# A change to a kernel

A Trainium2 kernel in raw Bass. Each change is traced through the code before it is run; then its result is given, and at the end why.

## The inputs

From the reference program:

~~~python
kernel_name = 'mk_gnn_preln_d4_gnn_r16_a83d61'
~~~

The reference program's inputs, by name, type and shape:

~~~text
x: float32 [3125, 128]
src: int32 [50000]
dst: int32 [50000]
edge_weight: float32 [50000]
L0_gnn_W0: float32 [128, 64]
L0_gnn_b0: float32 [64]
L0_gnn_W1: float32 [128, 64]
L0_gnn_b1: float32 [64]
L0_gnn_fc0: float32 [64, 1]
L0_gnn_bf0: float32 [1]
L0_gnn_fc1: float32 [64, 1]
L0_gnn_bf1: float32 [1]
L1_gnn_W_lin: float32 [128, 128]
L1_gnn_b_lin: float32 [128]
L1_gnn_W_att: float32 [256, 4]
L1_gnn_b_att: float32 [4]
L2_gnn_Wq1: float32 [128, 512]
L2_gnn_bq1: float32 [512]
L2_gnn_Wk1: float32 [128, 512]
L2_gnn_bk1: float32 [512]
L2_gnn_Wv1: float32 [128, 512]
L2_gnn_bv1: float32 [512]
L2_gnn_Ws1: float32 [128, 512]
L2_gnn_bs1: float32 [512]
L2_gnn_Wq2: float32 [512, 256]
L2_gnn_bq2: float32 [256]
L2_gnn_Wk2: float32 [512, 256]
L2_gnn_bk2: float32 [256]
L2_gnn_Wv2: float32 [512, 256]
L2_gnn_bv2: float32 [256]
L2_gnn_Ws2: float32 [512, 128]
L2_gnn_bs2: float32 [128]
L3_gnn_ln_gamma: float32 [128]
L3_gnn_ln_beta: float32 [128]
L3_gnn_W: float32 [128, 256]
L3_gnn_b: float32 [128]
~~~

## The kernel

This version passes the check below. Parts that the changes do not touch are left out, as marked.

~~~python
import concourse.bass as bass
from concourse import mybir
from contextlib import ExitStack
class Steps:
    def __init__(self, eng, sem, i, per, first=0):
        self.eng, self.sem, self.start, self.per, self.n = eng, sem, i * per + first, per, 0
    def did(self, ins):
        self.n += 1
        ins.then_inc(self.sem, 1)
    def link(self, ins):
        self.did(ins)
        self.eng.wait_ge(self.sem, self.start + self.n)
    def end(self):
        assert self.n == self.per, (self.n, self.per)
def gnn_stack(nc, a, out):
    f32, bf16, i32 = mybir.dt.float32, mybir.dt.bfloat16, mybir.dt.int32
    ALU, ACT, AX = mybir.AluOpType, mybir.ActivationFunctionType, mybir.AxisListType.X
    ds = bass.ds
    x_in, src_in, dst_in, w_in = a["x"], a["src"], a["dst"], a["edge_weight"]
    P, F = 128, 128
    N, E = x_in.shape[0], src_in.shape[0]
    NB = -(-N // P)
    NFULL = N // P
    NREST = N - NFULL * P
    NP = NB * P
# ... lines 26 to 37 left out
    CB = 5
    CH = NB // CB
    CN = CB * P
    BIG = float(2.0 ** 120)
    NG = J // HU
# ... lines 43 to 46 left out
    with ctx:
        def sb(name, shape, dt=f32):
            return ctx.enter_context(nc.sbuf_tensor(name, shape, dt))
# ... lines 50 to 74 left out
        ident = sb("ident", [P, P])
# ... lines 76 to 80 left out
        def view(base, at, shape, dt=f32):
# ... lines 82 to 93 left out
        def carve(at, shape, dt=f32):
            return view(work, at, shape, dt)
        accf = acc[:, :, :].rearrange("p a b -> p (a b)")
# ... lines 97 to 105 left out
        zero_b = carve(9664, [512], bf16)
# ... lines 107 to 109 left out
        ohTq = carve(4480, [2, HU * P], bf16)
        ohw = carve(4480, [4, 512])
# ... lines 112 to 117 stand in the diff
        ohhi1 = carve(5120, [2, HU * 26])
        pick1 = carve(5568, [HU * 104])
# ... lines 120 to 125 left out
        earlier = carve(7296, [2, HU * P], bf16)
# ... lines 127 to 188 left out
        hs = carve(0, [CB, F])
        xc = carve(640, [CB, F])
        sq = carve(1280, [CB, F])
        hT = carve(1920, [CN])
        vs = carve(2560, [CB, F])
        h_all, hn_all, msg_all = (accf[:, n * NP:(n + 1) * NP].rearrange("p (b f) -> p b f", f=F) for n in range(3))
        bst = view(accf, 3 * NP, [NB, 6])
        mean_var = view(accf, 3 * NP + 160, [NB, 2])
        dev, inv, shift = (accf[:, 3 * NP + 224 + 32 * n:3 * NP + 224 + 32 * n + NB] for n in range(3))
        st = sb("st", [P, 64])
        ps = ctx.enter_context(nc.psum_tensor("ps", [P, 8, 512], f32))
        psf = ps[:, :, :].rearrange("p a b -> p (a b)")
        psum_blocks = psf[:, 0:NP].rearrange("p (b f) -> p b f", f=P)
        node1 = sb("node1", [P, NB, 16])
# ... lines 203 to 206 left out
        rest = view(accf, 12000, [NB, 4])
        pE = sb("pE", [P, 2, HU, 4])
        zE = sb("zE", [P, 2, HU, 4])
        aS = sb("aS", [P, 2 * HU, 4])
        xl = bigf[:, 0:NP].rearrange("p (b f) -> p b f", f=F)
# ... lines 212 to 219 stand in the diff
        bl2 = rec_s_words[:, 0:896]
        flags = rec_s_words[:, 896:896 + 12 * NB].rearrange("p (b f) -> p b f", f=12)
        bv_part = carve(6528, [512], bf16)
        wlin = h2T[:, 384:512]
# ... lines 224 to 229 stand in the diff
        ws1 = sb("ws1", [P, 512])
        qk_rows = sb("qk_rows", [P, 4, 129])
        bq1T = sb("bq1T", [P, 4])
# ... lines 233 to 236 left out
        w3 = h2T[:, 1440:1696]
        wqT = carve(4608, [4, P])
        wkT = view(h2T, 1696, [4, 129])
        qk_w = wq1
        wq2 = [view(wq1, 0, [2, 256]), view(bigf, 3 * NP + CB * 512, [2, 256])]
# ... lines 242 to 245 left out
        rows3 = sb("rows3", [P, 4, 128])
# ... lines 247 to 272 left out
        s_wT = sem("weights_transposed")
        s_wTe = sem("weights_transposed_copied")
        NWT = 38
# ... lines 276 to 284 stand in the diff
            return t[ds(i * CN, CN), :].rearrange("(b p) f -> p b f", p=P)
        made = {}
        def ph(name):
            if name not in made:
                made[name] = sem(name)
            return made[name]
        rounds = {n: r for r, n in enumerate(("L0h1", "L0h2", "L1C", "L2A", "L2D", "L2F", "L3"))}
        rel_rounds = {n: r for r, n in enumerate(("L1", "L1C", "L2A", "L2D"))}
        EARLIER = {"L0h2": 1, "L3": 2, "L2D": 1}
        SHARED = {"L0h1": "sum", "L0h2": "sum", "L3": "sum", "L2A": "dot", "L2D": "dot"}
        RING = {"L0h2": 0, "L1C": 1, "L2A": 2, "L2C": 3, "L2D": 4, "L2F": 5}
# ... lines 296 to 307 stand in the diff
        FREE = {"n2": 1, "n2b": 2, "n3": 3}
        ROOTD = float(F) ** -0.5
# ... lines 310 to 320 left out
        def sig(name, what):
            return ph(SHARED.get(name, name) + what)
        def credit(eng, name, what, n):
            if name not in EARLIER:
                eng.sem_inc(sig(name, what), n)
# ... lines 326 to 356 left out
        def _(sp):
            sp.wait_ge(s_pad, 1)
            for to, edges, loaded in ((kI, src_in, ph("sources_loaded")), (oI, dst_in, s_key), (wF, w_in, s_key)):
                sp.dma_start(to[:, 0:JM], edges[0:P * JM].rearrange("(p j) -> p j", j=JM)).then_inc(loaded, 16)
                sp.dma_start(to[0:EP, JM:JE], edges[P * JM:E].rearrange("(p j) -> p j", j=HU)).then_inc(loaded, 16)
# ... lines 362 to 366 left out
            def key_rows(o):
                sp.wait_ge(ph("keyT_written"), 16 * o + 16)
                with sp.Fori(0, NG // 2) as i:
                    for s in (0, 1):
                        sp.wait_ge(ph("key_rows_used"), o * NG + i * 2 + s + 1)
                        at = ds(i * 2 * HU + s * HU, HU)
                        sp.dma_start(loB[:, s, :], loT_dram[o][at, :].rearrange("t e -> (t e)").partition_broadcast(P)).then_inc(s_rowsB[s], 16)
# ... lines 374 to 404 left out
            with sp.Fori(0, CH) as i:
                sp.wait_ge(ph("n0_evac"), i + 2)
                sp.dma_start(table_rows(t_v0, i), vs).then_inc(ph("node_rows"), 16)
                sp.wait_ge(ph("node_rows"), ROWS["n0"] + i * 16 + 16)
# ... lines 409 to 532 left out
        def _(pool):
# ... lines 534 to 549 left out
            def scatter(o):
                def slots(i, h, free):
# ... lines 552 to 557 left out
                    at = slice(h * HU, (h + 1) * HU)
# ... lines 559 to 669 left out
        def _(dve):
            V = nc.vector
            flow = Steps(dve, ph("flow"), 0, 0)
# ... lines 673 to 742 left out
            def rows_of_edges(o):
# ... lines 744 to 754 left out
                def mask(i, s):
                    g = o * NG + i * 2 + s
                    dve.wait_ge(ph("compared"), g + 1)
                    V.tensor_tensor(earlier[:, s, :].rearrange("p (k e) -> p k e", e=P), psf[:, s * 1024:s * 1024 + HU * P].rearrange("p (k e) -> p k e", e=P),
                                    lower.unsqueeze(1).to_broadcast([P, HU, P]), ALU.mult).then_inc(ph("masked"), 1)
                def then(i, s):
# ... lines 761 to 775 left out
                    V.scalar_tensor_tensor(rowI[o][:, ds(i * 2 * HU + s * HU, HU)], low_, float(TP), high_, ALU.mult, ALU.add).then_inc(ph("rows_ready"), 1)
# ... lines 777 to 796 left out
            def layer_norm(s, xin, root_ready, to=hs):
                s.link(V.tensor_reduce(st[:, 0:CB], xin, AX, ALU.add))
                s.link(V.tensor_scalar(st[:, 8:8 + CB], st[:, 0:CB], 1.0 / F, None, ALU.mult))
                s.link(V.tensor_tensor(xc, xin, st[:, 8:8 + CB].unsqueeze(2).to_broadcast([P, CB, F]), ALU.subtract))
                s.link(V.tensor_tensor(sq, xc, xc, ALU.mult))
                s.link(V.tensor_reduce(st[:, 16:16 + CB], sq, AX, ALU.add))
                s.link(V.tensor_scalar(st[:, 24:24 + CB], st[:, 16:16 + CB], 1.0 / F, 1e-5, ALU.mult, ALU.add))
                root_ready()
                s.link(V.reciprocal(st[:, 40:40 + CB], st[:, 32:32 + CB]))
                s.link(V.tensor_tensor(to, xc, st[:, 40:40 + CB].unsqueeze(2).to_broadcast([P, CB, F]), ALU.mult))
# ... lines 807 to 809 left out
            def sweep_one_hots(name, o, weighted):
                def half(i, h):
                    dve.wait_ge(sig(name, "_product"), nth(name, i, h) + 1)
                    s = h % 2
                    at = slice(s * HU, (s + 1) * HU)
                    if weighted:
                        one_hots(ohm[:, at, :], o, i, h).then_inc(sig(name, "_plain"), 1)
                        dve.wait_ge(sig(name, "_plain"), nth(name, i, h) + 1)
                        w = rec[o][:, tiles_of(i, h), 2:3].to_broadcast([P, HU, P])
                        V.tensor_tensor(oh[:, at, :], ohm[:, at, :], w, ALU.mult).then_inc(sig(name, "_onehot"), 1)
                    else:
                        one_hots(oh[:, at, :], o, i, h).then_inc(sig(name, "_onehot"), 1)
# ... lines 822 to 833 left out
            dve.sem_inc(ph("node_turned"), 1)
            with dve.Fori(0, CH) as i:
                s = Steps(dve, ph("node_dve"), i, NLN, DONE["n0"])
                dve.wait_ge(ph("node_turned"), TURNED["n0"] + i + 1)
                layer_norm(s, x[:, ds(i * CB, CB), :], lambda: dve.wait_ge(ph("node_root"), ROOTS["n0"] + i + 1))
# ... lines 839 to 849 left out
            dve.wait_ge(ph("node_rows"), ROWS["n0"] + 16 * CH)
# ... lines 851 to 855 left out
            V.memset(zero_b, 0.0).then_inc(ph("sums_zero"), 1)
            sweep_one_hots("L0h1", 0, True)
            dve.wait_ge(ph("closed"), CLOSED["L0h1"])
# ... lines 859 to 861 left out
            def encode(hop, agg, dg):
# ... lines 863 to 868 left out
                link(V.reciprocal(r, t))
                link(V.tensor_tensor(r, r, m, ALU.mult))
                link(V.tensor_tensor(y, agg, bc(r, 64), ALU.mult))
                link(V.tensor_tensor(y, y, brow[:, 0:1, hop * 64:hop * 64 + 64].to_broadcast([P, NB, 64]), ALU.add))
                link(V.tensor_tensor(q, y, brow[:, 1:2, hop * 64:hop * 64 + 64].to_broadcast([P, NB, 64]), ALU.mult))
# ... lines 874 to 880 left out
            dve.wait_ge(s_w0, 128)
            encode(0, acc[:, :, 0:64], acc[:, :, 128])
# ... lines 883 to 888 stand in the diff
            bv_all, bv_now, bv_out = bv4[:, :, :].rearrange("p h f -> p (h f)"), bv_part[0:12, :], bv12[:, :, :].rearrange("p h f -> p (h f)")
            for n in range(3):
# ... lines 891 to 893 left out
                if n == 0:
                    link(V.tensor_scalar(bv_out, bv_now, third[:, 0:1], None, ALU.mult))
# ... lines 896 to 915 stand in the diff
                    lk_(V.tensor_copy(parts[n], value))
                    if n < 2:
                        lk_(V.tensor_tensor(value, value, parts[n], ALU.subtract))
            for table, values in ((node12, node1[:, :, 12:16]), (node11, node1[:, :, 0:4])):
# ... lines 920 to 925 left out
            def scores_first(i, h):
# ... lines 927 to 934 left out
                V.tensor_tensor(hi, bc(dhiF[:, tiles_of(i, h)], NB),
                                bval[:, 0:NB].unsqueeze(1).to_broadcast([P, HU, NB]), ALU.is_equal).then_inc(ph("L1_high"), 1)
# ... lines 937 to 1055 left out
            link(V.memset(zero_b, 0.0))
# ... lines 1057 to 1059 left out
            link(V.tensor_tensor(xl, xl, bc(tmN[:, :], F), ALU.mult))
            link(V.tensor_tensor(x[:, :, :], x[:, :, :], xl, ALU.add))
            ahead(dve, messages_first, messages)
            dve.wait_ge(ph("closed"), CLOSED["L1C"])
            link(V.tensor_tensor(x[:, :, :], x[:, :, :], psum_blocks, ALU.add))
# ... lines 1065 to 1085 stand in the diff
                    V.tensor_tensor(big[:, i * CB + b, :].rearrange("p (h f) -> p h f", f=F), ps[:, 2 + b, :].rearrange("p (h f) -> p h f", f=F),
                                    qk_rows[:, :, 0:F], ALU.add).then_inc(ph("n2_evac"), 1)
                V.tensor_tensor(node1[:, i * CB:(i + 1) * CB, 0:4], ps[:, 7, 0:CB * 4].rearrange("p (b f) -> p b f", f=4),
                                qk_rows[:, :, F].unsqueeze(1).to_broadcast([P, CB, 4]), ALU.add).then_inc(ph("n2_evac"), 1)
            statistics("n2")
# ... lines 1091 to 1093 left out
            link(V.tensor_copy(rest, node1[:, :, 0:4]))
# ... lines 1095 to 1143 left out
            def first_head(i, h, k):
# ... lines 1145 to 1149 left out
                V.tensor_tensor(ohw[:, k % 4:k % 4 + 2, 0:P], ohm[:, s * HU + k:s * HU + k + 2, :],
                                relw[:, s, k:k + 2, 1:2].to_broadcast([P, 2, P]), ALU.mult).then_inc(ph("L2C_onehot"), 1)
            def values_l2c(i, h, nxt):
# ... lines 1153 to 1155 left out
                def add(k):
                    dve.wait_ge(ph("L2C_product"), m * HU + k + 1 + 4)
                    part = acc[:, ds(blocks[k], 1), :]
                    V.tensor_tensor(part, part, ps[:, k % 4, :].unsqueeze(1), ALU.add).then_inc(ph("L2C_added"), 1)
# ... lines 1160 to 1242 left out
            dve.sem_inc(ph("scored"), 1)
            softmax(2, 1, 2, False)
# ... lines 1245 to 1251 stand in the diff
                m = half_no(i, h)
                dve.wait_ge(ph("L2F_product"), m + 1)
# ... lines 1254 to 1268 left out
            dve.wait_ge(ph("closed"), CLOSED["L2F"])
            link(V.tensor_tensor(x[:, :, :], x[:, :, :], psum_blocks, ALU.add))
            dve.sem_inc(ph("node_turned"), 1)
# ... lines 1272 to 1274 left out
            for i in range(CH):
                part = slice(i * CB, (i + 1) * CB)
                dve.wait_ge(ph("node_normed"), NORMED["n3b"] + (i + 1) * CB)
# ... lines 1278 to 1283 left out
            for i in range(CH):
                part = slice(i * CB, (i + 1) * CB)
                dve.wait_ge(ph("node_mm"), MM["n3"] + i + 1)
# ... lines 1287 to 1293 left out
            dve.wait_ge(ph("closed"), CLOSED["L3"])
            dve.sem_inc(ph("node_turned"), 1)
            for i in range(CH):
                part = slice(i * CB, (i + 1) * CB)
                V.tensor_tensor(acc[:, part, 0:F], psum_blocks[:, part, :], bc(sums[:, part, 3], F), ALU.mult).then_inc(ph("node_dve"), 1)
            for i in range(CH):
                part, at = slice(i * CB, (i + 1) * CB), 1024 + 2048 * (i % 2)
                dve.wait_ge(ph("node_mm"), MM["n4"] + i + 1)
                V.tensor_tensor(x[:, part, :], x[:, part, :], psf[:, at:at + CN].rearrange("p (b f) -> p b f", f=F),
                                ALU.add).then_inc(ph("node_dve"), 1)
        @block.scalar
        def _(act):
            A = nc.scalar
            act.sem_inc(ph("counts_kept"), 2)
            def keep_counts(o):
                act.wait_ge(ph("keyT_turned"), o + 1)
                A.activation(loTs[0:JQ, :, :].rearrange("p q e -> p (q e)"), ps[0:JQ, 7, :], ACT.Copy).then_inc(ph("keyT_copied"), 1)
                with act.Fori(0, NG // 2) as i:
                    for s in (0, 1):
                        act.wait_ge(ph("counted"), o * NG + i * 2 + s + 3)
                        A.activation(counts[:, :, ds(i * 2 * HU + s * HU, HU)],
                                     ps[:, 4 + s, 0:HU * NB].rearrange("p (k b) -> p b k", b=NB), ACT.Copy).then_inc(ph("counts_kept"), 1)
            def high_bases(o):
                act.wait_ge(ph("sort_steps"), SORTED["bases"] + o * 4)
                with act.Fori(0, NG // 2) as i:
                    for s in (0, 1):
                        act.wait_ge(ph("found"), o * NG + i * 2 + s + 1)
                        A.activation(base_hi[:, s, :].rearrange("p (k b) -> p k b", b=NB), bases_of(i, s),
                                     ACT.Copy).then_inc(ph("base_high"), 1)
            keep_counts(0)
            high_bases(0)
            act.sem_inc(ph("node_mm"), 1)
            act.sem_inc(ph("node_stored"), 1)
            with act.Fori(0, CH) as i:
                act.wait_ge(ph("node_dve"), DONE["n0"] + i * NLN + VAR)
                A.activation(st[:, 32:32 + CB], st[:, 24:24 + CB], ACT.Sqrt).then_inc(ph("node_root"), 1)
                act.wait_ge(ph("node_turned"), TURNED["n0"] + i + 2)
                act.wait_ge(ph("node_mm"), MM["n0"] + i + 1)
                A.activation(hT, psf[:, 0:CN], ACT.Copy).then_inc(ph("node_hT"), 1)
                act.wait_ge(ph("node_mm"), MM["n0"] + i + 2)
                act.wait_ge(ph("node_stored"), STORED["n0"] + i + 1)
                A.activation(vs.rearrange("p b f -> p (b f)"), psf[:, 1024:1024 + CN], ACT.Copy).then_inc(ph("n0_evac"), 1)
# ... lines 1336 to 1339 left out
            A.activation(relTs[0:TQ, :, :].rearrange("p q e -> p (q e)"), ps[0:TQ, 7, :], ACT.Copy).then_inc(s_rele, 1)
            act.wait_ge(s_relp, 2)
            A.activation(dloTs[0:TQ, :, :].rearrange("p q e -> p (q e)"), ps[0:TQ, 6, :], ACT.Copy).then_inc(s_rele, 1)
            act.wait_ge(s_w0, 128)
            for hop in (0, 1):
                act.wait_ge(ph("l0e_sum"), hop + 1)
                A.activation(l0_small[:, 4, 0:NB], l0_small[:, 3, 0:NB], ACT.Sigmoid,
                             bias=bf_b[:, hop:hop + 1]).then_inc(ph("l0e_gate"), 1)
            act.wait_ge(s_wt, NWT * 16)
            act.wait_ge(s_wT, 1)
# ... lines 1350 to 1355 stand in the diff
            A.activation(qk_w[:, 0:384].rearrange("p (h f) -> p h f", f=F), three[:, :, 0:F], ACT.Copy)
            A.activation(qk_w[:, 384:512], ps[:, 6, 0:F], ACT.Copy)
# ... lines 1358 to 1373 stand in the diff
                act.wait_ge(ph("sm_ends_turned"), n + 1)
                A.activation(rows[0:H, 0, 0:TQ], ps[0:H, 5, 0:TQ], ACT.Copy)
                A.activation(rows[0:H, 1, 0:TQ], ps[0:H, 5, P:P + TQ], ACT.Copy).then_inc(ph("sm_ends_copied"), 1)
# ... lines 1377 to 1379 left out
                if not show:
                    for h in range(H):
                        act.wait_ge(ph("sm_returned"), (0, 0, 4)[n] + h + 1)
                        A.activation(alpha[:, :, h].rearrange("p (r q) -> p q r", q=4),
                                     ps[:, h, 0:T].rearrange("p (q r) -> p q r", q=4), ACT.Copy, scale=factor).then_inc(ph("sm_back"), 1)
# ... lines 1385 to 1387 left out
            A.activation(relTs[0:TQ, :, :].rearrange("p q e -> p (q e)"), ps[0:TQ, 7, :], ACT.Copy).then_inc(s_rele, 1)
            def exp_l1c(i, h):
# ... lines 1390 to 1402 stand in the diff
                act.wait_ge(ph("node_turned"), TURNED["n2"] + i + 2)
                A.activation(h2T[:, i * CN:(i + 1) * CN], psf[:, 0:CN], ACT.Copy).then_inc(ph("node_hT"), 1)
            root("n2")
            norm("n2", 0, h_all, ACT.Relu, x)
            for i in range(CH):
                if i + 1 < CH:
                    norm("n2", i + 1, h_all, ACT.Relu, x)
# ... lines 1410 to 1423 left out
            def weigh_heads(i, h):
# ... lines 1425 to 1428 left out
                for k in range(HU):
                    act.wait_ge(ph("L2C_product"), m * HU + k + 1)
                    for hd in (0,) * (k >= HU - 2) + (1, 2) + (3,) * (k in BY_ACT):
                        ins = A.activation(ohw[:, k % 4, hd * P:(hd + 1) * P], ohm[:, s * HU + k, :], ACT.Copy,
                                           scale=relw[:, s, k, 1 + hd:2 + hd])
                    ins.then_inc(ph("L2C_scaled"), 1)
            each_half(act, weigh_heads)
            def keep_flags(i):
                act.wait_ge(ph("n2b_fl"), i + 1)
                A.activation(flT[0:12, i % 2, :], psf[0:12, 1024:1024 + CN], ACT.Copy).then_inc(ph("n2b_flT"), 1)
            act.wait_ge(ph("kept"), KEPT["L2C"])
            keep_flags(0)
            for i in range(CH):
                for h in range(4):
                    act.wait_ge(ph("n2b_o"), i * 4 + h + 1)
                    at = 2048 - 1024 * (h % 2)
                    A.activation(acc[:, i * CB:(i + 1) * CB, h * P:(h + 1) * P], psf[:, at:at + CN].rearrange("p (b f) -> p b f", f=P),
                                 ACT.Relu, bias=bs1T[:, h:h + 1]).then_inc(ph("n2b_h1"), 1)
# ... lines 1447 to 1449 left out
            def late_in(i, n):
                act.wait_ge(ph("late_evac"), i * 2 + n + 1)
                A.activation(late_h[:, n, :].unsqueeze(1), acc[:, ds(i * 2 + n, 1), :], ACT.Copy).then_inc(ph("late_in"), 1)
# ... lines 1453 to 1459 left out
            A.activation(sums[:, :, 0], deg[1][:, :], ACT.Sqrt).then_inc(ph("deg_root"), 1)
            def scale_l2f(i, h):
# ... lines 1462 to 1465 left out
                for k in range(HU):
                    act.wait_ge(ph("L2F_taken"), m * HU + k + 1)
                    A.activation(mixed[:, k % 4, :], ring256[:, h * HU + k, 0:F], ACT.Copy,
                                 scale=relw[:, s, k, 1:2]).then_inc(ph("L2F_scaled"), 1)
# ... lines 1470 to 1476 left out
            for i in range(CH):
                act.wait_ge(ph("node_turned"), TURNED["n3"] + i + 2)
                A.activation(h2T[:, i * CN:(i + 1) * CN], psf[:, 0:CN], ACT.Copy).then_inc(ph("node_hT"), 1)
            for i in range(CH):
                act.wait_ge(ph("node_turned"), TURNED["n4"] + i + 2)
                A.activation(h2T[:, i * CN:(i + 1) * CN], psf[:, 2048 * (i % 2):2048 * (i % 2) + CN], ACT.Copy).then_inc(ph("node_hT"), 1)
        @block.tensor
        def _(pe):
# ... lines 1485 to 1505 left out
            def find(o):
                def compare(i, s):
# ... lines 1508 to 1510 left out
                    for k in range(HU):
                        at = s * 1024 + k * P
# ... lines 1513 to 1515 left out
                def add_up(i, s):
# ... lines 1517 to 1520 left out
                    for k in range(HU):
                        to = ps[:, 4 + s, k * NB:(k + 1) * NB]
                        tile, part = slice(k * P, (k + 1) * P), slice(k * NB, (k + 1) * NB)
                        M.matmul(to, ohTl[:, s, tile], base_hi[:, s, part], start=True, stop=False)
                        M.matmul(to, ohTl[:, s, tile], base_lo[:, s, part], start=False, stop=False)
                        last = M.matmul(to, earlier[:, s, tile], ohhi[:, s, part], start=False, stop=True)
                    last.then_inc(ph("found"), 1)
                end = NG // 2 - 1
# ... lines 1529 to 1531 left out
                with pe.Fori(0, end) as i:
                    add_up(i, 1)
                    compare(i + 1, 0)
                    add_up(i + 1, 0)
                    compare(i + 1, 1)
# ... lines 1537 to 1543 stand in the diff
                return last
            def sweep_sums(name, o, width, degrees=False):
                product = sig(name, "_product")
                credit(pe, name, "_product", 2)
                banks = 8 if degrees else 7
                open_sums(banks, True)
# ... lines 1550 to 1565 left out
                open_sums(banks, False).then_inc(ph("closed"), 1)
# ... lines 1567 to 1575 left out
            with pe.Fori(0, CH) as i:
                pe.wait_ge(ph("node_dve"), DONE["n0"] + i * NLN + NLN)
                for b in range(CB):
                    last = M.transpose(psf[:, b * P:(b + 1) * P], hs[:, b, :], ident[:, :])
                last.then_inc(ph("node_turned"), 1)
                pe.wait_ge(ph("node_hT"), HT["n0"] + i + 1)
# ... lines 1582 to 1585 left out
                last.then_inc(ph("node_mm"), 1)
# ... lines 1587 to 1589 left out
            def rel_transpose(v, bank):
                for q in range(4):
                    last = M.transpose(ps[0:TQ, bank, q * P:(q + 1) * P], v[:, q * TQ:(q + 1) * TQ], ident[:, :])
# ... lines 1593 to 1597 left out
            rel_transpose(dloF, 6)
            pe.wait_ge(s_rele, 2)
            pe.wait_ge(ph("sums_zero"), 1)
# ... lines 1601 to 1610 stand in the diff
                                    start=True, stop=True)
                return last
            def by_nodes(at, pairs):
                for c, w in ((0, 512), (512, CN - 512)):
                    for n, (wt, mv) in enumerate(pairs):
                        last = M.matmul(psf[:, at + c:at + c + w], wt, mv(c, w), start=n == 0, stop=n == len(pairs) - 1)
                return last
            pe.wait_ge(s_wt, NWT * 16)
            pe.wait_ge(ph("node_turned"), TURNED["n1"] + 1)
            for h in range(4):
                M.transpose(ps[:, 7, h * P:(h + 1) * P], wq1[:, h * P:(h + 1) * P], ident[:, :])
# ... lines 1622 to 1648 stand in the diff
                s = h % 2
                m = half_no(i, h)
# ... lines 1651 to 1653 left out
                for k in range(HU):
                    bank, at = 2 * s + k // 4, (k % 4) * 104
                    for c in range(3):
                        M.matmul(ps[:, bank, at:at + 100].rearrange("p (b f) -> p b f", f=4), ohTd[:, s, k * P:(k + 1) * P],
                                 node12[:, :, c, :], start=c == 0, stop=c == 2)
                    for c in range(3):
                        last = M.matmul(ps[:, bank, at + 100:at + 104].rearrange("p (b c f) -> p b c f", b=1, c=1), ohTr[:, s, k * P:(k + 1) * P],
                                        node11[:, ds(blocks[k], 1), c:c + 1, :], start=c == 0, stop=c == 2)
# ... lines 1662 to 1664 left out
            def softmax(n, H, show):
# ... lines 1666 to 1675 left out
                M.transpose(ps[0:H, 5, P:P + TQ], keyR[0:TQ, XR - 1:XR].to_broadcast([TQ, H]), ident[0:TQ, 0:TQ]).then_inc(ph("sm_ends_turned"), 1)
                for part in (0, 1):
                    pe.wait_ge(ph("sm_local"), 2 * n + part + 1)
                    M.transpose(ps[0:H, 5, 2 * P:2 * P + TQ], tot[0:TQ, 0:H, XR - 1], ident[0:TQ, 0:TQ])
                    M.transpose(ps[0:H, 5, 3 * P:3 * P + TQ], tot[0:TQ, 0:H, 0], ident[0:TQ, 0:TQ]).then_inc(ph("sm_row_ends"), 1)
                    pe.wait_ge(ph("sm_carry"), 2 * n + part + 1)
                    M.transpose(ps[0:TQ, 6, 0:H], rows[0:H, 10, 0:TQ], ident[0:H, 0:H])
                    M.transpose(ps[0:TQ, 6, 8:8 + H], rows[0:H, 11, 0:TQ], ident[0:H, 0:H]).then_inc(ph("sm_carried"), 1)
# ... lines 1684 to 1704 left out
            for what in ("_product", "_looked"):
                pe.sem_inc(ph("L1C" + what), 2)
# ... lines 1707 to 1722 left out
            open_sums(7, False).then_inc(ph("closed"), 1)
            pe.wait_ge(ph("kept"), KEPT["L1C"])
            def turn_h(stage, i, h):
                pe.wait_ge(ph("node_normed"), NORMED[stage] + (i + 1) * CB)
                if i:
                    pe.wait_ge(ph("node_hT"), HT[stage] + i)
                for b in range(CB):
                    last = M.transpose(psf[:, b * P:(b + 1) * P], h[:, i * CB + b, :], ident[:, :])
                last.then_inc(ph("node_turned"), 1)
            turn_h("n2", 0, h_all)
            for i in range(CH):
                pe.wait_ge(ph("node_hT"), HT["n2"] + i + 1)
# ... lines 1735 to 1738 left out
                for b in range(CB):
                    nodes = h2T[:, i * CN + b * P:i * CN + (b + 1) * P]
                    M.matmul(ps[:, 7, b * 4:(b + 1) * 4], nodes, qk_b[:, :], start=True, stop=True)
                    M.matmul(ps[:, 2 + b, :], nodes, qk_w[:, :], start=True, stop=True).then_inc(ph("n2_qk"), 1)
            pe.wait_ge(ph("stage_free"), FREE["n2"])
# ... lines 1744 to 1831 left out
            with pe.Fori(0, G - 1) as i:
# ... lines 1833 to 1840 left out
            softmax(2, 2, False)
            pe.wait_ge(ph("sums_zero"), 3)
# ... lines 1843 to 1849 stand in the diff
                pe.wait_ge(ph("L2F_onehot"), m + 1)
                for k in range(HU):
                    pe.wait_ge(ph("L2F_mixed"), m * HU + k + 1)
                    M.matmul(psum_blocks[:, ds(blocks[k], 1), :], ohv[:, (h % 2) * HU + k, :], mixed[:, k % 4, :].unsqueeze(1),
                             start=False, stop=False).then_inc(ph("L2F_taken"), 1)
# ... lines 1855 to 1861 stand in the diff
                pe.wait_ge(ph("node_hT"), HT["n3b"] + i + 1)
                if i:
                    pe.wait_ge(ph("n3_rows"), CH + i)
                by_block(w3T[:, 0, :], h2T[:, i * CN:(i + 1) * CN]).then_inc(ph("node_mm"), 1)
            pe.wait_ge(ph("sums_zero"), 4)
            sweep_sums("L3", 1, F)
            def turn_sums(i):
                pe.wait_ge(ph("node_dve"), DONE["n4"] + (2 if i == 0 else CH))
                if i >= 2:
                    pe.wait_ge(ph("node_hT"), HT["n4"] + i - 1)
                for b in range(CB):
                    at = 2048 * (i % 2) + b * P
                    last = M.transpose(psf[:, at:at + P], acc[:, i * CB + b, 0:F], ident[:, :])
                last.then_inc(ph("node_turned"), 1)
            def times_w3(i):
                pe.wait_ge(ph("node_hT"), HT["n4"] + i + 1)
                if i >= 2:
                    pe.wait_ge(ph("node_dve"), DONE["n4"] + CH + i - 1)
                for b in range(CB):
                    at = 1024 + 2048 * (i % 2) + b * P
                    last = M.matmul(psf[:, at:at + P], h2T[:, i * CN + b * P:i * CN + (b + 1) * P], w3T[:, 1, :], start=True, stop=True)
                last.then_inc(ph("node_mm"), 1)
# ... lines 1884 to 1904 left out
~~~

## The check

Each version is built for the chip and then run in the instruction-level simulator with its race detector on. The run must end, and the outputs must be finite and agree with the reference within bounds. A version can fail by a data race, a semaphore race, a deadlock, NaN or inf, wrong values, a read of memory that it has not written, or a refusal by the build. The simulator fills memory that was never written with NaN and refuses most reads of bytes that still belong to an earlier tile.

## Change 1, to the kernel above

~~~diff
--- before.py
+++ after.py
@@ -112,6 +112,7 @@
         prod = carve(5504, [4, 512])
         ohv = carve(8192, [2 * HU, P])
         mixed = carve(10240, [4, P])
+        zero_f = carve(10752, [512], bf16)
         ohTr = carve(0, [2, HU * P], bf16)
         ohTd = carve(2048, [2, HU * P], bf16)
         dloB = carve(4096, [2, HU * P], bf16)
@@ -212,8 +213,8 @@
         q2 = bigf[:, 0:2 * NP].rearrange("p (b f) -> p b f", f=256)
         s2 = bigf[:, 2 * NP:3 * NP].rearrange("p (b f) -> p b f", f=F)
         kv = bigf[:, 3 * NP:3 * NP + CB * 512].rearrange("p (b f) -> p b f", f=512)
-        xlT = carve(3200, [CN])
-        qT = carve(3840, [2, CN])
+        hT_all = accf[:, NP:2 * NP]
+        wlinT = carve(5120, [P])
         flT = carve(5120, [2, CN], bf16)
         wk2 = carve(7552, [4, 256])
         rec_s_words = rec[0][:, :, :].rearrange("p t w -> p (t w)")
@@ -224,6 +225,7 @@
         watt = sb("watt", [P, 8])
         blinT = sb("blinT", [P, 1])
         battb = sb("battb", [P, 4])
+        att_rows = sb("att_rows", [P, 8])
         wq1 = sb("wq1", [P, 512])
         wk1 = h2T[:, 928:1440]
         wv1 = sb("wv1", [P, 512])
@@ -276,9 +278,8 @@
         block = ctx.enter_context(nc.Block())
         NLN = 9
         VAR = 6
-        N1 = NLN + 3
         DONE, at_ = {}, 0
-        for stage, per in (("n0", NLN), ("n1", N1), ("n4", 2)):
+        for stage, per in (("n0", NLN), ("n4", 2)):
             DONE[stage] = at_
             at_ += CH * per
         def table_rows(t, i):
@@ -296,12 +297,14 @@
         CLOSED = {"L0h1": 1, "L0h2": 2, "L1C": 3, "L2F": 4, "L3": 5}
         KEPT = {"L0h1": 1, "L1C": 2, "L2C": 3}
         SCORED = {"L1": 1, "L2A": 2, "L2D": 3}
-        TURNED = {"n0": 0, "n1": CH + 1, "n2": 2 * (CH + 1), "n3": 3 * (CH + 1), "n4": 4 * (CH + 1)}
-        ROOTS = {"n0": 0, "n1": CH, "n2": 2 * CH, "n3": 2 * CH + 1}
-        NORMED = {"n2": 0, "n3": NB, "n3b": 2 * NB}
-        VARS = {"n2": 0, "n3": 1, "n3b": 2}
-        HT = {"n0": 0, "n1": CH, "n2": 2 * CH, "n3b": 3 * CH, "n4": 4 * CH}
-        MM = {"n0": 0, "n1": CH + 1, "n3": 2 * CH + 1, "n4": 3 * CH + 1}
+        BANKS = [range(b, min(b + 4, NB)) for b in range(0, NB, 4)]
+        NBK = len(BANKS)
+        TURNED = {"n0": 0, "n1": CH + 1, "n2": CH + NBK + 2, "n3": 2 * CH + NBK + 3, "n4": 3 * CH + NBK + 4}
+        ROOTS = {"n0": 0, "statistics": CH}
+        NORMED = {"n1": 0, "n2": NB, "n3": 2 * NB, "n3b": 3 * NB}
+        VARS = {"n1": 0, "n2": 1, "n3": 2, "n3b": 3}
+        HT = {"n0": 0, "n1": CH, "n2": CH + NBK, "n3b": 2 * CH + NBK, "n4": 3 * CH + NBK}
+        MM = {"n0": 0, "n1": CH + 1, "n3": CH + NBK + 1, "n4": 2 * CH + NBK + 1}
         STORED = {"n0": 0, "n2": CH + 1, "n2b": 2 * CH + 2, "late": 3 * CH + 3, "n3": 3 * CH + 3 + G}
         FILLED = {"n2": 0, "n2b": CH, "late": 2 * CH, "n3": 2 * CH + G}
         ROWS = {"n0": 0, "n2": 16 * CH, "n2b": 32 * CH, "n3": 48 * CH}
@@ -883,6 +886,21 @@
             sweep_one_hots("L0h2", 0, True)
             dve.wait_ge(ph("closed"), CLOSED["L0h2"])
             encode(1, psum_blocks[:, :, 0:64], psum_blocks[:, :, 64])
+            def statistics(stage, wait=None):
+                for b in range(NB):
+                    if wait is not None:
+                        dve.wait_ge(ph("node_normed"), wait + b + 1)
+                    flow.did(V.bn_stats(bst[:, b, :], (x if wait is None else h_all)[:, b, :]))
+                dve.wait_ge(ph("flow"), flow.start + flow.n)
+                for b in range(NB):
+                    flow.did(V.bn_aggr(mean_var[:, b, :], bst[:, b, :]))
+                dve.wait_ge(ph("flow"), flow.start + flow.n)
+                link(V.tensor_scalar(dev, mean_var[:, :, 1], 1e-5, None, ALU.add))
+                dve.sem_inc(ph("node_stats"), 1)
+                dve.wait_ge(ph("node_root"), ROOTS["statistics"] + VARS[stage] + 1)
+                link(V.reciprocal(inv, dev))
+                link(V.scalar_tensor_tensor(shift, mean_var[:, :, 0], -1.0, inv, ALU.mult, ALU.mult))
+                dve.sem_inc(ph("node_stats"), 1)
             dve.wait_ge(s_wt, NWT * 16)
             for n in range(3):
                 link(V.tensor_reduce(third[:, n:n + 1], ident[0:12, 4 * n:4 * n + 4], AX, ALU.add))
@@ -896,20 +914,18 @@
                 else:
                     link(V.scalar_tensor_tensor(bv_out, bv_now, third[:, n:n + 1], bv_out, ALU.mult, ALU.add))
             dve.sem_inc(ph("node_turned"), 1)
-            with dve.Fori(0, CH) as i:
-                s = Steps(dve, ph("node_dve"), i, N1, DONE["n1"])
-                dve.wait_ge(ph("node_turned"), TURNED["n1"] + i + 1)
-                layer_norm(s, x[:, ds(i * CB, CB), :], lambda: dve.wait_ge(ph("node_root"), ROOTS["n1"] + i + 1))
-                s.link(V.tensor_scalar(hs, hs, 0.0, None, ALU.max))
-                dve.wait_ge(ph("node_mm"), MM["n1"] + i + 1)
-                s.link(V.tensor_tensor(xl[:, ds(i * CB, CB), :], psf[:, 1024:1024 + CN].rearrange("p (b f) -> p b f", f=F),
-                                       rows3[:, 3:4, :].to_broadcast([P, CB, F]), ALU.add))
-                dve.wait_ge(ph("n1_att"), i + 1)
-                pa = psf[:, 3072:3072 + CB * 8].rearrange("p (b f) -> p b f", f=8)
-                s.link(V.tensor_tensor(node1[:, ds(i * CB, CB), 0:4], pa[:, :, 0:4],
-                                       battb[:, :].unsqueeze(1).to_broadcast([P, CB, 4]), ALU.add))
-                s.link(V.tensor_copy(node1[:, ds(i * CB, CB), 12:16], pa[:, :, 4:8]))
-                s.end()
+            statistics("n1")
+            dve.wait_ge(s_wTe, 2)
+            link(V.tensor_tensor(att_rows[:, 0:4], att_rows[:, 0:4], battb[:, :], ALU.add))
+            scores_of = ps[:, 7, 0:NB * 8].rearrange("p (b f) -> p b f", f=8)
+            for n, bank in enumerate(BANKS):
+                part = slice(bank[0], bank[-1] + 1)
+                dve.wait_ge(ph("node_mm"), MM["n1"] + n + 1)
+                link(V.tensor_tensor(xl[:, part, :], psum_blocks[:, part, :], rows3[:, 3:4, :].to_broadcast([P, len(bank), F]), ALU.add))
+            link(V.tensor_tensor(node1[:, :, 0:4], scores_of[:, :, 0:4],
+                                 att_rows[:, 0:4].unsqueeze(1).to_broadcast([P, NB, 4]), ALU.add))
+            link(V.tensor_tensor(node1[:, :, 12:16], scores_of[:, :, 4:8],
+                                 att_rows[:, 4:8].unsqueeze(1).to_broadcast([P, NB, 4]), ALU.add))
             link(V.memset(ohhi1, 1.0))
             def split(lk_, parts, value):
                 for n in range(3):
@@ -1065,21 +1081,6 @@
             dve.sem_inc(ph("kept"), 1)
             dve.sem_inc(ph("node_turned"), 1)
             dve.sem_inc(ph("node_stored"), 1)
-            def statistics(stage, wait=None):
-                for b in range(NB):
-                    if wait is not None:
-                        dve.wait_ge(ph("node_normed"), wait + b + 1)
-                    flow.did(V.bn_stats(bst[:, b, :], (x if wait is None else h_all)[:, b, :]))
-                dve.wait_ge(ph("flow"), flow.start + flow.n)
-                for b in range(NB):
-                    flow.did(V.bn_aggr(mean_var[:, b, :], bst[:, b, :]))
-                dve.wait_ge(ph("flow"), flow.start + flow.n)
-                link(V.tensor_scalar(dev, mean_var[:, :, 1], 1e-5, None, ALU.add))
-                dve.sem_inc(ph("node_stats"), 1)
-                dve.wait_ge(ph("node_root"), ROOTS["n2"] + VARS[stage] + 1)
-                link(V.reciprocal(inv, dev))
-                link(V.scalar_tensor_tensor(shift, mean_var[:, :, 0], -1.0, inv, ALU.mult, ALU.mult))
-                dve.sem_inc(ph("node_stats"), 1)
             def keep_n2(i):
                 for b in range(CB):
                     dve.wait_ge(ph("n2_qk"), i * CB + b + 1)
@@ -1245,7 +1246,7 @@
             link(V.tensor_scalar(sums[:, :, 3], deg[0][:, :], 1.0, None, ALU.max))
             V.tensor_scalar(deg[1][:, :], deg[1][:, :], 1.0, None, ALU.max).then_inc(ph("deg_ready"), 1)
             dve.wait_ge(ph("sm_back"), 6)
-            link(V.memset(zero_b, 0.0))
+            link(V.memset(zero_f, 0.0))
             dve.sem_inc(ph("sums_zero"), 1)
             def mix(i, h):
                 s = h % 2
@@ -1350,6 +1351,7 @@
             A.activation(wqT[:, :, :].rearrange("p h f -> p (h f)"), ps[:, 7, :], ACT.Copy, scale=ROOTD)
             A.activation(wkT[:, :, 0:F], ps[:, 6, :].rearrange("p (h f) -> p h f", h=4), ACT.Copy)
             A.activation(bq1T[:, :], bq1T[:, :], ACT.Copy, scale=ROOTD)
+            A.activation(wlinT, ps[:, 5, 256:384], ACT.Copy)
             A.activation(w3T[:, :, :].rearrange("p a b -> p (a b)"), ps[:, 5, 0:256], ACT.Copy).then_inc(s_wTe, 1)
             act.wait_ge(s_wT, 2)
             three = ps[:, 7, 0:387].rearrange("p (h f) -> p h f", f=129)
@@ -1358,16 +1360,23 @@
             A.activation(qk_b[:, 0:3], three[:, :, F], ACT.Copy)
             A.activation(qk_b[:, 3:4], ps[:, 6, F:129], ACT.Copy)
             A.activation(qk_rows[:, 0:3, :].rearrange("p h f -> p (h f)"), ps[:, 5, 0:387], ACT.Copy)
+            A.activation(watt[:, :], ps[:, 6, 258:266], ACT.Copy)
+            A.activation(att_rows[:, :], ps[:, 6, 266:274], ACT.Copy)
             A.activation(qk_rows[:, 3, :], ps[:, 6, 129:258], ACT.Copy).then_inc(s_wTe, 1)
-            act.sem_inc(ph("n1_xlT"), 1)
-            with act.Fori(0, CH) as i:
-                act.wait_ge(ph("node_dve"), DONE["n1"] + i * (NLN + 3) + VAR)
-                A.activation(st[:, 32:32 + CB], st[:, 24:24 + CB], ACT.Sqrt).then_inc(ph("node_root"), 1)
-                act.wait_ge(ph("node_turned"), TURNED["n1"] + i + 2)
-                act.wait_ge(ph("n1_xlT"), i + 1)
-                A.activation(hT, psf[:, 0:CN], ACT.Copy).then_inc(ph("node_hT"), 1)
-                act.wait_ge(ph("n1_xlT"), i + 2)
-                A.activation(xlT, psf[:, 2048:2048 + CN], ACT.Identity, bias=blinT[:, 0:1]).then_inc(ph("n1_xlTe"), 1)
+            def root(stage):
+                act.wait_ge(ph("node_stats"), VARS[stage] * 2 + 1)
+                A.activation(dev, dev, ACT.Sqrt).then_inc(ph("node_root"), 1)
+                act.wait_ge(ph("node_stats"), VARS[stage] * 2 + 2)
+            def norm(stage, i, to, what, x_):
+                for b in range(i * CB, (i + 1) * CB):
+                    A.activation(to[:, b, :], x_[:, b, :], what, bias=shift[:, b:b + 1], scale=inv[:, b:b + 1]).then_inc(ph("node_normed"), 1)
+            root("n1")
+            for i in range(CH):
+                norm("n1", i, h_all, ACT.Relu, x)
+            for n, bank in enumerate(BANKS):
+                act.wait_ge(ph("node_turned"), TURNED["n1"] + n + 2)
+                part = slice(bank[0] * P, (bank[-1] + 1) * P)
+                A.activation(hT_all[:, part], psf[:, part], ACT.Copy).then_inc(ph("node_hT"), 1)
             def softmax(n, H, show, factor=1.0):
                 act.wait_ge(ph("sm_keys_turned"), n + 1)
                 A.activation(keyR[0:TQ, :], ps[0:TQ, 4, :], ACT.Copy).then_inc(ph("sm_keys_copied"), 1)
@@ -1390,13 +1399,6 @@
                 act.wait_ge(ph("L1C_dve"), half_no(i, h) * 5 + 3)
                 A.activation(pE[:, h % 2, :, 0:4], zE[:, h % 2, :, :], ACT.Exp).then_inc(ph("L1C_exp"), 1)
             each_half(act, exp_l1c)
-            def root(stage):
-                act.wait_ge(ph("node_stats"), VARS[stage] * 2 + 1)
-                A.activation(dev, dev, ACT.Sqrt).then_inc(ph("node_root"), 1)
-                act.wait_ge(ph("node_stats"), VARS[stage] * 2 + 2)
-            def norm(stage, i, to, what, x_):
-                for b in range(i * CB, (i + 1) * CB):
-                    A.activation(to[:, b, :], x_[:, b, :], what, bias=shift[:, b:b + 1], scale=inv[:, b:b + 1]).then_inc(ph("node_normed"), 1)
             def keep_h2(i):
                 act.wait_ge(ph("node_normed"), NORMED["n2"] + (i + 1) * CB)
                 act.sem_inc(ph("node_filled"), 1)
@@ -1537,7 +1539,7 @@
                 add_up(end, 1)
                 pe.wait_ge(ph("sort_steps"), SORTED["ends"] + o * 4)
                 M.matmul(ps[:, 7, 0:T], ones[0:NB, :], flagT[0:NB, :], start=True, stop=True).then_inc(ph("map_ready"), 1)
-            def open_sums(banks, first):
+            def open_sums(banks, first, zero_b=zero_b):
                 for bank in range(banks):
                     w = P if bank >= 6 else 512
                     last = M.matmul(ps[:, bank, 0:w], zero_b[:, 0:P], zero_b[:, 0:w], start=first, stop=not first)
@@ -1601,10 +1603,6 @@
             sweep_sums("L0h1", 0, F, True)
             pe.wait_ge(ph("kept"), KEPT["L0h1"])
             sweep_sums("L0h2", 0, 65)
-            def transposes():
-                for b in range(CB):
-                    last = M.transpose(psf[:, b * P:(b + 1) * P], hs[:, b, :], ident[:, :])
-                return last
             def by_block(weights, turned=hT):
                 for b in range(CB):
                     last = M.matmul(psf[:, 1024 + b * P:1024 + (b + 1) * P], turned[:, b * P:(b + 1) * P], weights,
@@ -1622,27 +1620,30 @@
             for h in range(4):
                 M.transpose(ps[:, 6, h * P:(h + 1) * P], wk1[:, h * P:(h + 1) * P], ident[:, :])
             for h in range(2):
-                last = M.transpose(ps[:, 5, h * P:(h + 1) * P], w3[:, h * P:(h + 1) * P], ident[:, :])
-            last.then_inc(s_wT, 1)
+                M.transpose(ps[:, 5, h * P:(h + 1) * P], w3[:, h * P:(h + 1) * P], ident[:, :])
+            M.transpose(ps[:, 5, 256:384], wlin[:, :], ident[:, :]).then_inc(s_wT, 1)
             pe.wait_ge(s_wTe, 1)
             for h in range(4):
                 at = ps[:, 7, h * 129:(h + 1) * 129] if h < 3 else ps[:, 6, 0:129]
                 M.matmul(at, wqT[:, h, :], wkT[:, h, :], start=True, stop=True)
             for h in range(4):
                 at = ps[:, 5, h * 129:(h + 1) * 129] if h < 3 else ps[:, 6, 129:258]
-                last = M.matmul(at, bq1T[:, h:h + 1].to_broadcast([P, P]), wkT[:, h, :], start=True, stop=True)
-            last.then_inc(s_wT, 1)
+                M.matmul(at, bq1T[:, h:h + 1].to_broadcast([P, P]), wkT[:, h, :], start=True, stop=True)
+            M.matmul(ps[:, 6, 258:266], wlinT, watt[:, :], start=True, stop=True)
+            M.matmul(ps[:, 6, 266:274], blinT[:, 0:1].to_broadcast([P, P]), watt[:, :], start=True, stop=True).then_inc(s_wT, 1)
             pe.wait_ge(s_wTe, 2)
-            with pe.Fori(0, CH) as i:
-                pe.wait_ge(ph("node_dve"), DONE["n1"] + i * (NLN + 3) + NLN)
-                transposes().then_inc(ph("node_turned"), 1)
-                pe.wait_ge(ph("node_hT"), HT["n1"] + i + 1)
-                by_block(wlin[:, :]).then_inc(ph("node_mm"), 1)
-                by_nodes(2048, [(wlin[:, :], lambda c, w: hT[:, c:c + w])]).then_inc(ph("n1_xlT"), 1)
-                pe.wait_ge(ph("n1_xlTe"), i + 1)
-                for b in range(CB):
-                    last = M.matmul(psf[:, 3072 + b * 8:3072 + b * 8 + 8], xlT[:, b * P:(b + 1) * P], watt[:, :], start=True, stop=True)
-                last.then_inc(ph("n1_att"), 1)
+            for bank in BANKS:
+                pe.wait_ge(ph("node_normed"), NORMED["n1"] + bank[-1] + 1)
+                for b in bank:
+                    last = M.transpose(psum_blocks[:, b, :], h_all[:, b, :], ident[:, :])
+                last.then_inc(ph("node_turned"), 1)
+            for n, bank in enumerate(BANKS):
+                pe.wait_ge(ph("node_hT"), HT["n1"] + n + 1)
+                for b in bank:
+                    nodes = hT_all[:, b * P:(b + 1) * P]
+                    M.matmul(ps[:, 7, b * 8:(b + 1) * 8], nodes, watt[:, :], start=True, stop=True)
+                    last = M.matmul(psum_blocks[:, b, :], nodes, wlin[:, :], start=True, stop=True)
+                last.then_inc(ph("node_mm"), 1)
             pe.sem_inc(ph("L1_found"), 2)
             pe.sem_inc(ph("L1_picked"), 2)
             def score(i, h):
@@ -1843,7 +1844,7 @@
             pe.wait_ge(ph("sm_back"), 6)
             pe.sem_inc(ph("L2F_product"), 2)
             pe.sem_inc(ph("L2F_taken"), 4)
-            open_sums(7, True)
+            open_sums(7, True, zero_f)
             def sums_f(i, h):
                 m = half_no(i, h)
                 blocks = blocks_of(1, i, h)
@@ -1855,7 +1856,7 @@
                 pe.wait_ge(ph("L2F_taken"), m * HU + HU + 4)
                 pe.sem_inc(ph("L2F_product"), 1)
             each_half(pe, sums_f)
-            open_sums(7, False).then_inc(ph("closed"), 1)
+            open_sums(7, False, zero_f).then_inc(ph("closed"), 1)
             for i in range(CH):
                 pe.wait_ge(ph("n3_rows"), i + 1)
                 turn_h("n3b", i, hn_all)
~~~

### Trace

1. The diff by hunk.
   - Adds `zero_f` at work words 10752..11008 (512 bf16).
   - Removes `xlT` and `qT`; adds `hT_all = accf[:, NP:2 * NP]` and `wlinT = carve(5120, [P])`.
   - Adds the tensor `att_rows` [P, 8].
   - Drops `N1` and `DONE["n1"]`; renumbers ROOTS, NORMED and VARS, and TURNED, HT and MM with `NBK`.
   - Vector: moves `statistics` up and replaces the n1 loop with `statistics("n1")`, bank-wise `xl` adds and two score adds.
   - Vector, L2F: the memset goes to `zero_f`.
   - Scalar: copies out `wlinT`, `watt` and `att_rows`; replaces the n1 loop with root, norm and seven bank copies; moves `root` and `norm`.
   - Tensor: `open_sums` takes a zero operand; an extra transpose and two small matmuls; n1 runs over banks 0..6 with scores in bank 7; L2F opens and closes with `zero_f`.

2. Sizes. `open_sums` uses width P for bank 6, and `psf[:, 0:NP]` fits seven banks. With CB=5 and `xlT` formerly sitting 640 words before `qT`, CN=640. The constants fit NB=25, NP=3200 and CH=5. BANKS is then six ranges of 4 blocks plus `range(24, 25)`, so NBK=7.

3. `node_turned`. Vector adds 1, n0 adds 5 (total 6 = TURNED["n1"]), and Vector adds 1 before n1 (7). Tensor waits TURNED["n1"]+1 = 7. After bank 0 the value is 8, and Scalar waits 6+0+2 = 8. The middle bank n=3 gives 11 against 11, and the last bank n=6 gives 14 against 14. TURNED["n2"] = 5+7+2 = 14. n2 adds 1+5, giving 20 = TURNED["n3"]; TURNED["n4"] = 26, one more such stage. These agree.

4. `node_hT`: n0 ends at 5, n1 at 12 = HT["n2"], n2 at 17 = HT["n3b"], then 22 = HT["n4"]. `node_mm`: 1+5 = 6 = MM["n1"], +7 = 13 = MM["n3"], +5 = 18 = MM["n4"]. `node_dve`: 45 after n0, and DONE["n4"] = 45 now that the n1 links use `flow`. No printed line still uses DONE["n1"], ROOTS["n2"] or the `n1_*` semaphores.

5. `node_root`: five from n0, then `statistics("n1")` waits 5+0+1 = 6, which the single Sqrt in `root("n1")` gives. `node_stats`: Scalar waits 1 then 2 for n1, and 3 then 4 for n2 with VARS=1. `node_normed`: n1 uses 0..25 and NORMED["n2"] = 25. The calls of `statistics` for later stages are left out; printed users take the constants by name.

6. Could the engines wait in a ring? Vector increments `node_turned` before `statistics("n1")`. Tensor can then do the weights, `s_wT` 1, and Scalar answers with `s_wTe` 1. Tensor gives `s_wT` 2 and Scalar gives `s_wTe` 2, all without Vector. Scalar then waits for `node_stats` 1, which Vector reaches with no wait except `s_wt` and its own flow. Vector waits for the root, Tensor for `node_normed`. The graph has no cycle.

7. Weight stage in PSUM. The `wlin` transpose fills bank 5 columns 256..384, and its increment `s_wT` is now on the last transpose. Matmuls complete in program order, so it covers all of them. Scalar copies `wlinT` before the w3T copy that carries `s_wTe`; Scalar is a strict FIFO, and the next Tensor write to bank 5 follows `pe.wait_ge(s_wTe, 1)`. Bank 6 holds 0..129, 129..258, 258..266 and 266..274, within 512 columns. Each group is start and stop in one instruction, so a cleared bit hurts nothing.

8. Does overwriting `watt` race with its readers? Both Tensor reads come before `s_wT` 2, and Scalar writes `watt` after `act.wait_ge(s_wT, 2)`. Tensor reads the new `watt` after `s_wTe` 2. The transfer that fills `watt` is awaited by `pe.wait_ge(s_wt, NWT * 16)`, if it is among the 38; its line is left out, though no other weight wait is printed before the former use.

9. Arithmetic. `matmul(out, lhsT, rhs)` is lhsT.T @ rhs, so `wlinT` against `watt` gives wlin @ watt, [in, 8]. Nodes against that gives h @ wlin @ watt. The broadcast `blinT` column gives blin @ watt on every partition. The old path scored (h @ wlin + blin) @ watt: the same sum. `battb` is added to columns 0:4 only, and 4:8 receive just the bias product, as before when `xlT` carried the bias. The normal form is relu(x*inv - mean*inv), with inv from sqrt(var + 1e-5): the same normalisation. Only rounding differs.

10. Work words 5120..5248. `wqT` ends at 5120, so there is no overlap with it. `dloB` (4096..5120) also ends there. `ohhi1` begins at 5120, but `link(V.memset(ohhi1, 1.0))` comes after Vector has waited for every `node_mm` of n1, past the Tensor read of `wlinT`. `flT` is much later. `ohTq` covers 4480..5504 and thus already `wqT`; no use of it is printed in this span.

11. The acc ranges: `h_all` 0..3200, `hT_all` 3200..6400, bst from 9600, mean_var from 9760, dev 9824, inv 9856, shift 9888. All are disjoint. Printed readers of acc before this are `encode(0, acc...)`, linked on Vector, so the bytes are free of them. Whether a left-out view of acc lives across n1 is not printed.

12. The n1 loop over banks. Tensor transposes block b once `node_normed` reaches bank[-1]+1: 4 for bank 0, 16 for n=3, 25 for n=6. Scalar copies bank n only after its increment, while Tensor is on another bank. Tensor writes bank n again after `node_hT` HT["n1"]+n+1, so the transposed data has been copied. Vector reads bank n after `node_mm` MM["n1"]+n+1, when Tensor has moved to bank n+1 and bank 7. No two engines share a bank.

13. Bank 7 takes 25*8 = 200 columns. Vector reads it after the seventh `node_mm`, when Tensor has finished. Could Tensor start `score` into banks 0..3 while Vector still reads them? Its own waits are left out, but it reads `node12` and `node11`, which Vector writes after these linked adds, so their readiness orders it.

14. `att_rows`: Scalar writes it before `s_wTe` 2, and Vector waits `s_wTe` 2 before the in-place add. `battb` is behind Vector's `s_wt` wait. Vector's added PSUM reads take one PSUM input each.

15. `zero_f`. `mixed` ends at 10240+512 = 10752, so they abut. `ohv` (8192, 16*P) would reach 10240 if fp32, over `zero_b` at 9664; `zero_f` stays clear of it at the closing matmuls. The memset is linked before `sums_zero`, and Tensor waits 3. Does L3 then find `zero_b` zero? Tensor waits `sums_zero` 4, a further increment whose producing lines are left out; a separate signal points to a fresh memset. The size of `work` is also left out.

16. Removed waits: those on `n1_xlT`, `n1_att` and `n1_xlTe` guarded only `hT`, `xlT` and banks 4..6 of the old loop, which no longer run. The default `zero_b=zero_b` binds the outer view.

17. Weighing: every counter balances and no printed access is unordered. The riskiest new access is the early use of acc by `h_all` and `hT_all`; on its PSUM side it is closed by `act.wait_ge(ph("node_turned"), TURNED["n1"] + n + 2)` and `pe.wait_ge(ph("node_hT"), HT["n1"] + n + 1)`, with each group exactly one bank. What remains is unseen layout: acc tenants, the length of `work`, and the L3 memset. The forecast is a pass.

Verdict before the run: it passes the check (chance of passing: 77 in 100).

### Result

The version passed the check. It also gave the right result on a Trainium2 chip.

## Why change 1 passed

A near version failed with a data race:

~~~text
PsumBankConflict: PSUM bank conflict (core 0): Activation READ(ps) and the earlier PE WRITE(ps) both use PSUM bank 1, partitions 0-31, and nothing orders them: the earlier instruction is PE instruction #6183 and engine Activation is only synchronized with PE instructions through #6180.
Prior Instruction I-13624 :  PE Matmult out=[dt.float32@ps_set+896:[[4096, 128], [1, 128]]] in=[dt.float32@ident_set:[[128, 128], [1, 128]], dt.float32@acc_set+896:[[12800, 128], [1, 128]]] start_tensor_calc=True stop_tensor_calc=True is_transpose=True tile_size=(128, 128) tile_position=(0, 0) 
[cut]
~~~

From that version to this one:

~~~diff
--- before.py
+++ after.py
@@ -298,10 +298,12 @@
         KEPT = {"L0h1": 1, "L1C": 2, "L2C": 3}
         SCORED = {"L1": 1, "L2A": 2, "L2D": 3}
-        TURNED = {"n0": 0, "n1": CH + 1, "n2": 2 * (CH + 1), "n3": 3 * (CH + 1), "n4": 4 * (CH + 1)}
+        BANKS = [range(b, min(b + 4, NB)) for b in range(0, NB, 4)]
+        NBK = len(BANKS)
+        TURNED = {"n0": 0, "n1": CH + 1, "n2": CH + NBK + 2, "n3": 2 * CH + NBK + 3, "n4": 3 * CH + NBK + 4}
         ROOTS = {"n0": 0, "statistics": CH}
         NORMED = {"n1": 0, "n2": NB, "n3": 2 * NB, "n3b": 3 * NB}
         VARS = {"n1": 0, "n2": 1, "n3": 2, "n3b": 3}
-        HT = {"n0": 0, "n1": CH, "n2": 2 * CH, "n3b": 3 * CH, "n4": 4 * CH}
-        MM = {"n0": 0, "n1": CH + 1, "n3": 2 * CH + 1, "n4": 3 * CH + 1}
+        HT = {"n0": 0, "n1": CH, "n2": CH + NBK, "n3b": 2 * CH + NBK, "n4": 3 * CH + NBK}
+        MM = {"n0": 0, "n1": CH + 1, "n3": CH + NBK + 1, "n4": 2 * CH + NBK + 1}
         STORED = {"n0": 0, "n2": CH + 1, "n2b": 2 * CH + 2, "late": 3 * CH + 3, "n3": 3 * CH + 3 + G}
         FILLED = {"n2": 0, "n2b": CH, "late": 2 * CH, "n3": 2 * CH + G}
@@ -917,12 +919,12 @@
             link(V.tensor_tensor(att_rows[:, 0:4], att_rows[:, 0:4], battb[:, :], ALU.add))
             scores_of = ps[:, 7, 0:NB * 8].rearrange("p (b f) -> p b f", f=8)
-            for i in range(CH):
-                part = slice(i * CB, (i + 1) * CB)
-                dve.wait_ge(ph("node_mm"), MM["n1"] + i + 1)
-                link(V.tensor_tensor(xl[:, part, :], psum_blocks[:, part, :], rows3[:, 3:4, :].to_broadcast([P, CB, F]), ALU.add))
-                link(V.tensor_tensor(node1[:, part, 0:4], scores_of[:, part, 0:4],
-                                     att_rows[:, 0:4].unsqueeze(1).to_broadcast([P, CB, 4]), ALU.add))
-                link(V.tensor_tensor(node1[:, part, 12:16], scores_of[:, part, 4:8],
-                                     att_rows[:, 4:8].unsqueeze(1).to_broadcast([P, CB, 4]), ALU.add))
+            for n, bank in enumerate(BANKS):
+                part = slice(bank[0], bank[-1] + 1)
+                dve.wait_ge(ph("node_mm"), MM["n1"] + n + 1)
+                link(V.tensor_tensor(xl[:, part, :], psum_blocks[:, part, :], rows3[:, 3:4, :].to_broadcast([P, len(bank), F]), ALU.add))
+            link(V.tensor_tensor(node1[:, :, 0:4], scores_of[:, :, 0:4],
+                                 att_rows[:, 0:4].unsqueeze(1).to_broadcast([P, NB, 4]), ALU.add))
+            link(V.tensor_tensor(node1[:, :, 12:16], scores_of[:, :, 4:8],
+                                 att_rows[:, 4:8].unsqueeze(1).to_broadcast([P, NB, 4]), ALU.add))
             link(V.memset(ohhi1, 1.0))
             def split(lk_, parts, value):
@@ -1372,7 +1374,8 @@
             for i in range(CH):
                 norm("n1", i, h_all, ACT.Relu, x)
-            for i in range(CH):
-                act.wait_ge(ph("node_turned"), TURNED["n1"] + i + 2)
-                A.activation(hT_all[:, i * CN:(i + 1) * CN], psf[:, i * CN:(i + 1) * CN], ACT.Copy).then_inc(ph("node_hT"), 1)
+            for n, bank in enumerate(BANKS):
+                act.wait_ge(ph("node_turned"), TURNED["n1"] + n + 2)
+                part = slice(bank[0] * P, (bank[-1] + 1) * P)
+                A.activation(hT_all[:, part], psf[:, part], ACT.Copy).then_inc(ph("node_hT"), 1)
             def softmax(n, H, show, factor=1.0):
                 act.wait_ge(ph("sm_keys_turned"), n + 1)
@@ -1630,12 +1633,12 @@
             M.matmul(ps[:, 6, 266:274], blinT[:, 0:1].to_broadcast([P, P]), watt[:, :], start=True, stop=True).then_inc(s_wT, 1)
             pe.wait_ge(s_wTe, 2)
-            for i in range(CH):
-                pe.wait_ge(ph("node_normed"), NORMED["n1"] + (i + 1) * CB)
-                for b in range(i * CB, (i + 1) * CB):
+            for bank in BANKS:
+                pe.wait_ge(ph("node_normed"), NORMED["n1"] + bank[-1] + 1)
+                for b in bank:
                     last = M.transpose(psum_blocks[:, b, :], h_all[:, b, :], ident[:, :])
                 last.then_inc(ph("node_turned"), 1)
-            for i in range(CH):
-                pe.wait_ge(ph("node_hT"), HT["n1"] + i + 1)
-                for b in range(i * CB, (i + 1) * CB):
+            for n, bank in enumerate(BANKS):
+                pe.wait_ge(ph("node_hT"), HT["n1"] + n + 1)
+                for b in bank:
                     nodes = hT_all[:, b * P:(b + 1) * P]
                     M.matmul(ps[:, 7, b * 8:(b + 1) * 8], nodes, watt[:, :], start=True, stop=True)
~~~

The easiest place to break was the n1 stage's sharing of `ps` banks. Tensor transposes into `psum_blocks`, Scalar copies out to `hT_all`, Tensor writes the same blocks again, and Vector reads them, with the engines overlapping on different blocks. The rule, from the PSUM skill page, is that two engines must be ordered per bank and quadrant, not per address.

A bank holds 512 words, four blocks of 128. `for b in range(0, NB, 4)` makes each unit of handoff exactly one bank, so `act.wait_ge(ph("node_turned"), TURNED["n1"] + n + 2)` covers every transpose into the bank that Scalar reads.

The near version handed over CB = 5 blocks, 640 words. Its first Scalar copy read words 0 to 639, banks 0 and 1. The message names a Tensor transpose at `ps_set+896`, which is block 7, words 896 to 1023 of bank 1, reading `acc_set+896`, block 7 of `h_all`. That belongs to the second group, so the Scalar wait for the first group did not order it: instruction #6183 against #6180. The reader is likely the first `hT_all` copy; its line is cut from the message. Block 7 and words 512 to 639 are disjoint addresses in one bank.

The trace in hindsight. The forecast was right. Step 12 decided it: "No two engines share a bank" for the block banks, by running the handoff bank by bank. Bank 7 was covered by step 13, since Vector's score reads come after the seventh `node_mm`. Recounted: NB = 25 gives seven banks, `node_turned` 8, 11 and 14, `node_hT` 12, `node_mm` 13, all as traced.

Step 5 is false where it says that the calls of `statistics` for later stages are left out: `statistics("n2")` is printed, and only the later ones are not. This does not touch the forecast. Step 2 inferred CN from a former layout although `CN = CB * P` is printed.

The result settles the doubts of steps 5, 8, 11 and 15 that rested on left-out lines: other `statistics` calls, the wait for `watt`, acc tenants, the length of `work`, the memset before L3. Step 13 also rested on unseen waits of `score`.

To carry over. When a change lets one engine fill PSUM while another drains it, convert each signalled group to word ranges and check that, where nothing orders a group's drain against the next group's writes, the group does not end inside a 512-word fp32 bank that the next group writes in the same quadrants.
